# Graph attention over sorted edges, with projections, aggregation and two normalisations

A Trainium2 kernel in raw Bass, and a series of changes to it. Each change is traced through the code, then its result is given.

The kernel projects 6250 node rows to queries, keys and values, attends over 106250 edges, and then scales, adds and normalises the 49 aggregated tiles. The attention part runs 440 pairs of edge visits through a ring of 8 kv slots, as unrolled ends around a hardware loop on each compute engine. Pool copies row numbers into idx and gathers K and V rows, the vector engine multiplies, reduces and clips the scores, and ACT takes exponentials. ACT, the vector engine and Pool share the weighting of V by head, and the tensor engine supplies query rows through q_ps and accumulates weighted rows in acc, which ACT evicts to agg. Explicit semaphores order the engines against each other: s_g for gathers, s_exp, s_v and s_w for weighting, s_qx for query rows, and s_seg for the last round.

## The inputs

The reference program's inputs, by name, type and shape:

~~~text
x: float32 [6250, 512]
src: int32 [106250]
dst: int32 [106250]
L0_gnn_virt_h: float32 [1, 512]
L0_gnn_virt_edge_index: int32 [2, 1]
L0_gnn_Wq: float32 [512, 512]
L0_gnn_Wk: float32 [512, 512]
L0_gnn_Wv: float32 [512, 512]
L0_gnn_bn_gamma: float32 [512]
L0_gnn_bn_beta: float32 [512]
~~~

## The kernel

This version passes the check below. Parts that the changes do not touch are left out, as marked.

~~~python
from contextlib import ExitStack
import concourse.bass as bass
from concourse import mybir
F32 = mybir.dt.float32
BF16 = mybir.dt.bfloat16
I32 = mybir.dt.int32
F32R = mybir.dt.float32r
U32 = mybir.dt.uint32
ALU = mybir.AluOpType
ACT = mybir.ActivationFunctionType
AX = mybir.AxisListType
P = 128
N_NODES, DIM, HEADS = 6250, 512, 8
D_HEAD = DIM // HEADS
N_EDGES = 106250
TILES = -(-N_NODES // P)
ROWS = TILES * P
BLOCKS = -(-N_EDGES // P)
BLOCKS_IN = BLOCKS + 1
STAIRS = BLOCKS + TILES - 1
PAIRS = -(-STAIRS // 2)
VISITS = 2 * PAIRS
VTILES = -(-(VISITS + 1) // P)
VCOLS = VTILES * P
RING = 8
ROUNDS = PAIRS // RING
IDX_PAIRS = 2
DIGITS_AT = 36
LB_PAIRS = 2
CHUNKS = DIM // P
SKIP = 65536.0
KEEP, X_RING, FIRST_X = 36, 4, 4
LOADS = 8
SQ_RING = 7
X_SLOTS = 6
FIVE, POOL_PLACES, ACT_SCALES = 5, 35, (39, 41, 43, 45, 47)
RZ_EARLY, SCALED_EARLY, ADDED_EARLY = 40, 5, 3
XB_RING, XB_AHEAD = 4, 2
ACT_HEADS = 4
POOL_HEADS = 1
PE_HEAD, ACT_HEAD, DVE_HEAD, POOL_HEAD = 104, 152, 208, 84
BITS = 7
AGG = DIM + HEADS
KVW = 2 * DIM + HEADS
HALF = AGG // 2
X_EARLY = FIRST_X + 4 * X_SLOTS
VBODY = 2 * RING
LCOLS = VCOLS + P
MASKS = -(-(VISITS + VBODY - 2) // VBODY)
LAST_ROWS = N_NODES - (TILES - 1) * P
def wait(eng, sem, value):
    if not (isinstance(value, int) and value <= 0):
        eng.wait_ge(sem, value)
def wait_apart(eng, sem, value):
    if not isinstance(value, int):
        value = eng.snap(eng.to_reg(value))
        eng.wait_ge(sem, 1)
    wait(eng, sem, value)
def first_pass(p):
    return KEEP + p // 4 if p % 4 == 3 or p == TILES - 1 else p - p // 4
def pool_adds(p):
    return p % FIVE in (1, 3) and p < POOL_PLACES
def x_in_kv(kv, t, n=1):
    slot, first = (t - FIRST_X) // 4, (t - FIRST_X) % 4
    return kv[:, slot, :, :].rearrange("p a n -> p (a n)")[:, first * DIM:(first + n) * DIM]
def project(nc, block, xT, x, wq, wk, wv, beta, edges, dlast, xb_d, kv_d, q_d, t_d, cnt_d, lb_d, nb_d, tabs, kv, first, soft):
    src_t, bits_row, cnt_row, ident = tabs
    lb, nb, q_tile, zeros, less, eps = first
    DUOS = TILES // 2
    LAST = DUOS - 1
    LONE = TILES - 1
    SIDE = 3 * DIM // 2
    KLEFT = SIDE - DIM
    DEEP = CHUNKS // 2
    X_DUOS = 3
    with ExitStack() as ctx:
        def sb(name, shape, dt):
            return ctx.enter_context(nc.sbuf_tensor(name, shape, dt))
        def sem(name):
            return ctx.enter_context(nc.semaphore(name))
# ... lines 81 to 88 left out
        places = ctx.enter_context(nc.psum_tensor("places", [P, 4, 2 * DIM], F32))
        def spare(row, width, dt=F32, parts=P):
            flat = kv[0:parts, :, :, :].rearrange("p s a n -> p (s a n)")[:, row * KVW:row * KVW + width]
            return flat if dt is F32 else flat.bitcast(dt)
        dl, k128, ends = spare(0, BLOCKS_IN, I32), spare(1, BLOCKS_IN, I32), spare(2, BLOCKS_IN)
        below = spare(3, VCOLS)
# ... lines 95 to 118 left out
        s_xb = soft["s_xb"]
        s_wq = [sem(f"s_wq{k}") for k in range(DEEP)]
        s_wk, s_wv = sem("s_wk"), sem("s_wv")
        s_x = [sem(f"s_x{n}") for n in range(X_DUOS)]
        s_kva, s_kvb = soft["s_kva"], soft["s_kvb"]
        s_qa, s_qb, s_q, s_nb = (soft[n] for n in ("s_qa", "s_qb", "s_q", "s_nb"))
        s_lb = [soft[f"s_lb{n}"] for n in range(RING // LB_PAIRS)]
        s_mem = soft["s_mem"]
        s_prod, s_p1, s_kc = sem("s_prod"), sem("s_p1"), soft["s_kc"]
        s_sums, s_wt, s_u, s_split = sem("s_sums"), sem("s_wt"), sem("s_u"), soft["s_split"]
        s_c12, s_c21, s_c22 = sem("s_c12"), sem("s_c21"), sem("s_c22")
        s_iota, s_tab, s_digit, s_bits = sem("s_iota"), sem("s_tab"), sem("s_digit"), sem("s_bits")
        s_dl, s_rows, s_td, s_tb, s_lbd, s_bet = (soft[n] for n in ("s_dl", "s_rows", "s_td", "s_tb", "s_lbd", "s_bet"))
        s_xr, s_xbst = ([soft[f"{name}{n}"] for n in range(XB_RING)] for name in ("s_xr", "s_xbst"))
        s_visit, s_tr, s_trc, s_cnt = soft["s_visit"], sem("s_tr"), soft["s_trc"], sem("s_cnt")
        TABLE_DUO = 12
        def a_part(g, i, k):
            return x_sb[:, g % X_DUOS, i, k * DEEP:(k + 1) * DEEP, :]
        def b_part(k, j):
            return w_sb[:, k * DEEP:(k + 1) * DEEP, j * SIDE:(j + 1) * SIDE]
        def place(g, n):
            return places[:, (6 * g + n) % 4, :]
        def duo_x(g):
            return 16 * (g // X_DUOS + 1 + (g % X_DUOS == X_DUOS - 1))
        def made(g, m):
            return 1 + 7 * g + m
# ... lines 145 to 261 left out
        def _(pe):
            def product(out, left, right, fresh=True, told=True):
                for c in range(DEEP):
                    for cols in (slice(0, DIM), slice(DIM, SIDE)):
                        last = pe.matmul(out[:, cols], left[:, c, :], right[:, c, cols], start=fresh and c == 0,
                                         stop=c == DEEP - 1, skip_group_check=True)
                if told:
                    last.then_inc(s_prod, 1)
            def by_sum(g, n, k):
                pe.wait_ge(s_sums, 4 * g + k)
                wait(pe, s_wt, k if g == 0 else 0)
                product(place(g, n), s_sb[:, g % 2, k - 1, :, :], t_sb[:, k - 1, :, :])
            pe.wait_ge(s_x[X_DUOS - 1], 16)
# ... lines 275 to 280 left out
            for g in range(LAST):
# ... lines 282 to 312 left out
                pe.wait_ge(s_kc, g + 2)
                wait(pe, s_wt, 4 if g == 0 else 0)
                product(place(g, 4), a_part(g, 1, 1), t_sb[:, 3, :, :])
                pe.wait_ge(s_u, 3 * g + 1)
# ... lines 317 to 338 left out
        def _(act):
            def digits_after(n):
                return [BITS - 1 - (n - 21)] if 21 <= n < 21 + BITS else []
            def sign(b):
                act.wait_ge(s_digit, BITS - b)
                act.activation(lbits[:, b, :], digit[:, :], ACT.Identity, scale=2.0,
                               bias=minus[:, 0:1]).then_inc(s_bits, 1)
            act.wait_ge(s_prod, 2)
            act.copy(kv_a[:, :], place(-1, 5)).then_inc(s_kc, 1)
            for g in range(LAST):
                act.wait_ge(s_prod, made(g, 1))
                wait(act, s_u, 3 * (g - 1) + 1)
                act.copy(p1[:, :], place(g, 0)[:, 0:SIDE]).then_inc(s_p1, 1)
                for b in digits_after(3 * g):
                    sign(b)
                act.wait_ge(s_prod, made(g, 3))
                act.wait_ge(s_kva, 16 * (g + 1))
                act.copy(kv_a[:, 0:KLEFT], place(g, 0)[:, DIM:SIDE]).then_inc(s_kc, 1)
                for n in (3 * g + 1, 3 * g + 2):
                    for b in digits_after(n):
                        sign(b)
            act.wait_ge(s_prod, made(LAST, 1))
            act.wait_ge(s_kva, 16 * (LAST + 1))
            act.copy(kv_a[:, :], place(LAST, 0)).then_inc(s_kc, 1)
            act.wait_ge(s_kvb, 16 * LAST)
            for n in range(2):
                act.wait_ge(s_prod, made(LAST, 2 + n))
                act.copy(kv_b[:, n * DIM:(n + 1) * DIM],
                         place(LAST, 1)[:, n * DIM:(n + 1) * DIM]).then_inc(s_kc, 1)
        @block.vector
        def _(dve):
# ... lines 370 to 386 left out
            def x_sums(g):
                dve.wait_ge(s_x[g % X_DUOS], duo_x(g))
                if g > 1:
                    dve.wait_ge(s_prod, made(g - 2, 7))
                s1, s2, s3, s4 = (s_sb[:, g % 2, n, :, :] for n in range(4))
                dve.tensor_tensor(s1, a_part(g, 1, 0), a_part(g, 1, 1), ALU.add).then_inc(s_sums, 1)
                dve.wait_ge(s_sums, 4 * g + 1)
                dve.tensor_tensor(s2, s1, a_part(g, 0, 0), ALU.subtract).then_inc(s_sums, 1)
                dve.tensor_tensor(s3, a_part(g, 0, 0), a_part(g, 1, 0), ALU.subtract).then_inc(s_sums, 1)
                dve.wait_ge(s_sums, 4 * g + 2)
                dve.tensor_tensor(s4, a_part(g, 0, 1), s2, ALU.subtract).then_inc(s_sums, 1)
            def split(q, scores, n, done, stored):
                wait(dve, done, stored)
# ... lines 400 to 521 left out
            dve.wait_ge(s_prod, made(LAST, 4))
            split(q_a, place(LAST, 2)[:, 0:DIM], 2 * LAST + 1, s_qa, 16 * LAST)
            dve.wait_ge(s_prod, made(LAST, 5))
            split(q_b, place(LAST, 2)[:, DIM:2 * DIM], 2 * LAST + 2, s_qb, 16 * LAST)
            dve.wait_ge(s_prod, made(LAST, 6))
            split(q_c, place(LAST, 3)[:, 0:DIM], 2 * LAST + 3, s_qa, 0)
def attend(nc, block, kv_d, q_d, lb_d, nb_d, xb_d, tabs, agg, rz, kv, first, x_first, s_first, s_slots, soft):
    lb, nb, q_tile, zeros, less, eps = first
    src_t, bits_row, cnt_row, ident = tabs
    with ExitStack() as ctx:
        def sb(name, shape, dt):
            return ctx.enter_context(nc.sbuf_tensor(name, shape, dt))
        def ps(name, shape, dt):
            return ctx.enter_context(nc.psum_tensor(name, shape, dt))
        def sem(name):
            return ctx.enter_context(nc.semaphore(name))
        def sems(name):
            return [sem(f"{name}{s}") for s in range(RING)]
        idx = sb("idx", [P, RING, 2], I32)
        mm_sb = sb("mm_sb", [P, RING // 2, 2, 4 * P], F32R)
        raw = sb("raw", [P, RING, 2, HEADS], F32)
        idle = sb("idle", [P, 1], F32)
        acc = ps("acc", [P, 2, 2 * DIM], F32)
        mm_ps = ps("mm_ps", [P, 2, 4 * P], F32)
        q_ps = ps("q_ps", [P, 2, DIM], F32)
        s_g = [soft[f"s_g{s}"] for s in range(RING)]
        s_mul, s_red, s_clip, s_exp = sems("s_mul"), sems("s_red"), sems("s_clip"), sems("s_exp")
        s_v, s_seg = sems("s_v"), [soft[f"s_seg{s}"] for s in range(RING)]
        s_mm = [sem(f"s_mm{n}") for n in range(RING // 2)]
        s_t_first, s_w = sem("s_t_first"), sem("s_w")
        s_lb = [soft[f"s_lb{g}"] for g in range(RING // LB_PAIRS)]
        s_idx = [sem(f"s_idx{g}") for g in range(RING // IDX_PAIRS)]
        s_nb, s_q = soft["s_nb"], soft["s_q"]
        s_qx, s_evc, s_evict = (soft[n] for n in ("s_qx", "s_evc", "s_evict"))
        s_rz = soft["s_rz_early"]
        POOL_LAG, GATHER_LAG = 5, 6
        LOOKAHEAD, LAG = 4, 3
        def pipeline(eng, step, head):
            for q in range(-LOOKAHEAD, RING):
                step(q, q % RING, 1 + q // RING)
            with nc.Fori(1, ROUNDS - 1, engines=[eng.engine], head_slot={eng.engine: head}) as i:
                for s in range(RING):
                    step(i * RING + s, s, i + 1)
            for q in range((ROUNDS - 1) * RING, PAIRS + LAG):
                step(q, q % RING, q // RING + 1)
        def there(q):
            return not isinstance(q, int) or 0 <= q < PAIRS
        def unsignalled(q):
            return not isinstance(q, int) or q < PAIRS - RING
        def at(s, fills, ahead):
            return (s + ahead) % RING, fills + (s + ahead) // RING
        def follow(eng, tiles):
            now, before = eng.alloc_register("mask_now"), eng.alloc_register("mask_before")
            regs = [eng.alloc_register(f"tile_{n}") for n in range(tiles)]
            for r in (now, *regs):
                eng.reg_mov(r, 0)
            def fetch(mask):
                eng.reg_mov(before, now)
                if not isinstance(mask, int) or mask < MASKS:
                    eng.reg_load(now, bits_row[0:1, bass.ds(mask, 1)])
            def bit(k, earlier=False):
                mask = eng.snap(before if earlier else now, min_val=0, max_val=2 ** VBODY - 1)
                return (mask >> k) & 1
            fetch(0)
            return regs, fetch, bit
# ... lines 587 to 589 left out
        def heads(ap):
            return ap.rearrange("p a (h d) -> p a h d", d=D_HEAD)
        def weigh(eng, s, first, n):
            v = heads(kv[:, s, :, DIM:2 * DIM])[:, :, first:first + n, :]
            w = kv[:, s, :, 2 * DIM + first:2 * DIM + first + n].unsqueeze(3).broadcast_to([P, 2, n, D_HEAD])
            return eng.tensor_tensor(v, v, w, ALU.mult)
        @block.sync
        def _(sp):
            def load(t):
                sp.dma_start(q_tile[:, bass.ds(t % 2, 1), :].rearrange("p a n -> p (a n)"),
                             q_d[bass.ds(t * P, P), :]).then_inc(s_q, 16)
            sp.wait_ge(soft["s_tb"], 48)
            sp.wait_ge(soft["s_qa"], 16 * (TILES // 2 + 1))
            sp.wait_ge(soft["s_qb"], 16 * (TILES // 2))
            with sp.Fori(2, TILES) as t:
                used = sp.value_load(cnt_row[0:1, bass.ds(t - 2, 1)], min_val=1, max_val=VISITS)
                wait_apart(sp, s_qx, (used + 1) >> 1)
                sp.wait_ge(s_q, 16 * t)
                load(t)
            for t in range(FIRST_X):
                sp.dma_start(x_first[:, t, :], xb_d[t * P:(t + 1) * P, :]).then_inc(s_first, 16)
            for s in range(X_SLOTS):
                t = FIRST_X + 4 * s
                sp.wait_ge(s_seg[s], 1)
                sp.dma_start(x_in_kv(kv, t, 4).rearrange("p (t n) -> p t n", n=DIM),
                             xb_d[t * P:(t + 4) * P, :].rearrange("(t p) n -> p t n", p=P)).then_inc(s_slots, 16)
        @block.gpsimd
        def _(pool):
            def index(q, s, fills):
                last = s + IDX_PAIRS - 1
                wait_apart(pool, s_g[last], 32 * (fills - 1))
                pool.tensor_copy(idx[:, s:last + 1, :].rearrange("p a n -> p (a n)"),
                                 src_t[:, bass.ds(2 * q, 2 * IDX_PAIRS)]).then_inc(s_idx[s // IDX_PAIRS], 1)
            def gather(q, s, fills, u):
                if u == 0:
                    if s % IDX_PAIRS == 0:
                        wait_apart(pool, s_idx[s // IDX_PAIRS], fills)
                pool.indirect_dma_start(kv[:, s, u, 0:2 * DIM], None, kv_d,
                                        bass.IndirectOffsetOnAxis(idx[:, s, u:u + 1], 0),
                                        bounds_check=N_NODES - 1, oob_is_err=False
                                        ).then_inc(s_g[s], 16)
            def step(q, s, fills):
                p = q - POOL_LAG
                sp, fp = at(s, fills, -POOL_LAG)
                if there(q):
                    wait_apart(pool, s_w, q + 1 - GATHER_LAG)
                if there(q):
                    gather(q, s, fills, 0)
                if there(q + 2) and s % IDX_PAIRS == IDX_PAIRS - 2:
                    index(q + 2, *at(s, fills, 2))
                if there(q):
                    gather(q, s, fills, 1)
                if s % 2 and there(p):
                    wait_apart(pool, s_exp[sp], fp)
                    weigh(pool, sp, HEADS - POOL_HEADS, POOL_HEADS).then_inc(s_v[sp], 1)
            pool.wait_ge(soft["s_trc"], 1)
            index(0, 0, 1)
            pool.wait_ge(soft["s_kva"], 16 * (TILES // 2 + 1))
            pool.wait_ge(soft["s_kvb"], 16 * (TILES // 2 + 1))
            for s in range(RING):
                step(s, s, 1)
            with nc.Fori(1, ROUNDS, engines=[pool.engine], head_slot={pool.engine: POOL_HEAD}) as i:
                for s in range(RING):
                    step(i * RING + s, s, i + 1)
            for q in range(ROUNDS * RING, PAIRS + POOL_LAG):
                step(q, q % RING, q // RING + 1)
        @block.vector
        def _(dve):
            def ready(value):
                return value if isinstance(value, int) else dve.snap(dve.to_reg(value))
            def step(q, s, fills):
                (s1, f1), (s2, f2) = at(s, fills, -1), at(s, fills, -2)
                gathered, rows_of_q = ready(32 * fills), ready(q + 1)
                if there(q):
                    dve.wait_ge(s_g[s], gathered)
                    dve.wait_ge(s_qx, rows_of_q)
                    k = kv[:, s, :, 0:DIM]
                    dve.tensor_tensor(k, q_ps[:, :, :], k,
                                      ALU.mult).then_inc(s_mul[s], 1)
                if there(q - 1):
                    dve.wait_ge(s_red[s1], f1)
                    dve.tensor_scalar(raw[:, s1, :, :], raw[:, s1, :, :], -5.0, 5.0, ALU.max,
                                      ALU.min).then_inc(s_clip[s1], 1)
                if there(q - 2):
                    dve.wait_ge(s_exp[s2], f2)
                    weigh(dve, s2, ACT_HEADS, HEADS - ACT_HEADS - (POOL_HEADS if s % 2 == 0 else 0)).then_inc(s_w, 1)
                if there(q):
                    dve.wait_ge(s_mul[s], fills)
                    dve.tensor_reduce(raw[:, s, :, :], heads(kv[:, s, :, 0:DIM]), AX.X,
                                      ALU.add).then_inc(s_red[s], 1)
            pipeline(dve, step, DVE_HEAD)
            early = slice(0, RZ_EARLY)
            dve.wait_ge(s_evc, RZ_EARLY)
            dve.tensor_scalar(rz[:, early, :], agg[:, early, DIM:AGG], 1e-6, None, ALU.add).then_inc(s_rz, 1)
            dve.wait_ge(s_rz, 1)
            dve.reciprocal(rz[:, early, :], rz[:, early, :]).then_inc(s_rz, 1)
            dve.wait_ge(s_rz, 2)
            for t in [first_pass(p) for p in range(TILES) if not pool_adds(p)][:SCALED_EARLY]:
                r = rz[:, t, :].unsqueeze(2).broadcast_to([P, HEADS, D_HEAD])
                v = agg[:, t, 0:DIM].rearrange("p (h d) -> p h d", d=D_HEAD)
                dve.tensor_tensor(v, v, r, ALU.mult).then_inc(s_rz, 1)
        @block.scalar
        def _(act):
            act.wait_ge(soft["s_visit"], 4)
            act.wait_ge(soft["s_xb"], TILES)
            for n in range(XB_RING):
                act.wait_ge(soft[f"s_xbst{n}"], 16 * len(range(n, TILES, XB_RING)))
            act.memzero(idle[:, :]).then_inc(s_evict, 2)
            def bits_of(q, s):
                act.dma_start(lb[0:BITS + 1, s:s + LB_PAIRS, :].rearrange("b a n -> b (a n)"),
                              lb_d[:, bass.ds(q * 2 * P, LB_PAIRS * 2 * P)]).then_inc(s_lb[s // LB_PAIRS], 16)
            (tile_reg,), fetch, bit = follow(act, 1)
            def evict(t):
                par = t % 2
                both = acc[:, bass.ds(par, 1), DIM - HALF:DIM + HALF]
                act.copy(agg[:, bass.ds(t, 1), :], both).then_inc(s_evc, 1)
                wait_apart(act, s_evc, t + 1)
                act.mul(both.bitcast(U32), both.bitcast(U32), 0.0).then_inc(s_evict, 1)
            def weighed(s, u, h):
                v = kv[:, s, u, DIM + h * D_HEAD:DIM + (h + 1) * D_HEAD]
                return act.activation(v, v, ACT.Copy, scale=kv[:, s, u, 2 * DIM + h:2 * DIM + h + 1])
            def step(q, s, fills):
                e, a = q - LAG, q + 3
                se, fe = at(s, fills, -LAG)
                sa, fa = at(s, fills, 3)
                if s % 2 and there(a):
                    if isinstance(a, int) and a == 0:
                        act.wait_ge(s_t_first, 1)
                    else:
                        act.wait_ge(s_qx, q + 2)
                    act.activation(mm_sb[:, sa // 2, :, :], mm_ps[:, :, :], ACT.Relu,
                                   bias=less[:, 0:1]).then_inc(s_mm[sa // 2], 1)
                if there(q):
                    act.wait_ge(s_clip[s], fills)
                    act.activation(kv[:, s, :, 2 * DIM:KVW], raw[:, s, :, :], ACT.Exp).then_inc(s_exp[s], 1)
                    act.wait_ge(s_exp[s], fills)
                    for u in range(2):
                        for h in range(ACT_HEADS):
                            last = weighed(s, u, h)
                    last.then_inc(s_v[s], 1)
                if not isinstance(q, int) or q >= 0 and there(q + RING):
                    if s % LB_PAIRS == 0:
                        bits_of(q + RING, s)
                if there(e):
                    t0 = act.snap(tile_reg, min_val=0, max_val=TILES - 1)
                    over = act.snap(sum(bit((2 * (s - LAG) + n + VBODY - 2) % VBODY,
                                            earlier=2 * (s - LAG) + n + VBODY - 2 < VBODY) for n in (1, 2)),
                                    min_val=0, max_val=2)
                    with act.If(over > 0):
                        if unsignalled(e):
                            act.wait_ge(s_qx, q + 2)
                        else:
                            act.wait_ge(s_seg[se], 1)
                        evict(t0)
                        with act.If(over > 1):
                            evict((t0 + 1).with_bounds(min_val=1, max_val=TILES - 1))
                    act.reg_mov(tile_reg, t0 + over)
                if s == RING - 1:
                    fetch(q // RING + 2 if isinstance(q, int) else fills + 1)
            pipeline(act, step, ACT_HEAD)
        @block.tensor
        def _(pe):
            PLACES = RING
# ... lines 753 to 761 left out
                                  stop=True)
            pe.wait_ge(s_nb, 16)
            def step(q, s, fills):
                a, b, c = q + 4, q + 1, q - 2
                (sa, fa), (sb_, fb), (sc, fc) = at(s, fills, 4), at(s, fills, 1), at(s, fills, -2)
                if there(b):
                    tiles = []
                    for u in range(2):
                        v = 2 * sb_ + u
                        tile = pe.snap(pe.snap(tile_regs[(v - 1) % PLACES], min_val=0, max_val=TILES - 1)
                                       + bit(2 * s + u), min_val=0, max_val=TILES - 1)
                        pe.reg_mov(tile_regs[v % PLACES], tile)
                        tiles.append(tile)
                    multiplied = fills if isinstance(fills, int) else pe.to_reg(fills)
                    pe.wait_ge(s_mm[sb_ // 2], fb)
                    pe.wait_ge(s_q, 16 * (tiles[1] + 1))
                    for u in range(2):
                        for n in range(2):
                            part_q = q_tile[:, bass.ds(tiles[u] % 2, 1), n * DIM:(n + 1) * DIM].bitcast(F32R)
                            last = pe.matmul(q_ps[:, u, :], one_hot(sb_, u, 1), part_q, start=(n == 0),
                                             stop=(n == 1))
                            if u == n == 0 and there(q):
                                last._wait_ge(s_mul[s], multiplied)
                    last.then_inc(s_qx, 1)
                if isinstance(q, int) and q == 0:
                    clear()
                if there(c):
                    tiles = [pe.snap(tile_regs[(2 * sc + u) % PLACES], min_val=0, max_val=TILES - 1)
                             for u in range(2)]
                    pe.wait_ge(s_v[sc], (1 if sc % 2 else 2) * fc)
                    pe.wait_ge(s_w, c + 1)
                    pe.wait_ge(s_evict, tiles[1] + 1)
                    for u in range(2):
                        par = tiles[u] % 2
                        m = one_hot(sc, u, 0).bitcast(F32)
                        for n in range(2):
                            last = pe.matmul(acc[:, bass.ds(par, 1), DIM - (1 - n) * HALF:DIM + n * HALF], m,
                                             kv[:, sc, u, DIM + n * HALF:DIM + (n + 1) * HALF],
                                             start=False, stop=True, skip_group_check=True)
                    if not unsignalled(c):
                        last.then_inc(s_seg[sc], 1)
                if s % 2 == 0 and there(a):
                    pe.wait_ge(s_lb[sa // LB_PAIRS], 16 * fa)
                    m1, f1 = at(s, fills, 2)
                    wait(pe, s_mm[m1 // 2], f1)
                    for n in range(4):
                        pe.matmul(mm_ps[:, 0, n * P:(n + 1) * P], lb[:, sa + n // 2, n % 2 * P:(n % 2 + 1) * P],
                                  nb[:, :], start=True, stop=True)
                    last = pe.matmul(mm_ps[:, 1, :], nb[:, :], lb[:, sa:sa + 2, :], start=True, stop=True)
                    if isinstance(a, int) and a == 0:
                        last.then_inc(s_t_first, 1)
                if s == RING - 1:
                    fetch(q // RING + 2 if isinstance(q, int) else fills + 1)
            pipeline(pe, step, PE_HEAD)
def normalise(nc, block, xb_d, gamma, out, ident, agg, rz, kv, first, x_first, s_first, s_slots, soft):
    with ExitStack() as ctx:
        def sb(name, shape, dt):
            return ctx.enter_context(nc.sbuf_tensor(name, shape, dt))
        def sem(name):
            return ctx.enter_context(nc.semaphore(name))
# ... lines 822 to 830 left out
        banks = ctx.enter_context(nc.psum_tensor("banks", [P, 8, DIM], F32))
        SCALED, Y_BANKS = 4, 7
        rz_ps, mean_ps, var_ps = banks[:, 5, 0:TILES * HEADS], banks[:, 6, :], banks[:, 7, :]
        amp_ps = var_ps
        s_ld = [sem(f"s_ld{n}") for n in range(LOADS)]
        s_gam, s_one, s_rz, s_scale, s_ascale, s_hd, s_hp, s_pre, s_sum = (
            sem("s_gam"), sem("s_one"), sem("s_rz"), sem("s_scale"), sem("s_ascale"), sem("s_hd"), sem("s_hp"),
            sem("s_pre"), sem("s_sum"))
        s_d, s_sq, s_sqp, s_var, s_amp = sem("s_d"), sem("s_sq"), sem("s_sqp"), sem("s_var"), sem("s_amp")
        s_y, s_yx, s_pa, s_pv, s_st, s_mv, s_std = (sem("s_y"), sem("s_yx"), sem("s_pa"), sem("s_pv"), sem("s_st"),
                                                    sem("s_mv"), sem("s_std"))
        s_rs, s_sh, s_o, s_out = sem("s_rs"), sem("s_sh"), sem("s_o"), sem("s_out")
        ENDS = (3, *range(8, TILES - 5, FIVE), TILES - 2, TILES)
        GROUPS = len(ENDS)
        again = range(KEEP, TILES - X_RING)
        def row(t):
            return agg[:, t, 0:DIM]
        def by_head(ap):
            return ap.rearrange("p (h d) -> p h d", d=D_HEAD)
        def x_tile(t, last=False):
            n = t if t < KEEP else t - KEEP if last and t in again else KEEP + (t - KEEP) % X_RING
            if n < FIRST_X:
                return x_first[:, n, :]
            return x_in_kv(kv, n) if n < KEEP else x_sb[:, n - KEEP, :]
        def loaded(t, last=False):
            if t < FIRST_X:
# ... lines 857 to 859 left out
            in_order = [first_pass(p) for p in range(TILES) if first_pass(p) >= X_EARLY]
            n = len(in_order) + t - KEEP if last and t in again else in_order.index(t)
            return s_ld[n % LOADS], 16 * (n // LOADS + 1)
        def act_bank(k):
            return banks[:, 4 if k % 2 else 7, :]
        def group(g):
            return slice(ENDS[g - 1] if g else 0, ENDS[g])
        def group_of(t):
            return sum(t >= end for end in ENDS)
        def added(p):
            return (s_hp if pool_adds(p) else s_hd), sum(pool_adds(n) == pool_adds(p) for n in range(p + 1))
        pres = [p for p in range(POOL_PLACES - POOL_PLACES % FIVE)
                if p % FIVE == 3 or p % FIVE == 2 and p // FIVE % 2]
        AFTER = 7
        def in_pre(p):
            return p in pres or p + 2 in pres
        def sums_before_pre(k):
            return sum(not in_pre(n) for n in range(pres[k] + AFTER + 1)) + k + 1
# ... lines 878 to 882 left out
        def on_pe(t):
            return t % FIVE not in (2, 4)
        def lines_on_pe(t):
            return sum(on_pe(n) for n in range(t + 1))
        def bank(t):
            return (lines_on_pe(t) - 1) % Y_BANKS
        def line(t):
            return banks[:, bank(t), :] if on_pe(t) else row(t)
        def weights(t):
            return ones_last if t == TILES - 1 else ones
        @block.sync
        def _(sp):
            def load(t, last=False):
                done, value = loaded(t, last)
                wait(sp, done, value - 16)
                sp.dma_start(x_tile(t, last), xb_d[t * P:(t + 1) * P, :]).then_inc(done, 16)
            for p in range(TILES):
                t = first_pass(p)
                if t >= KEEP + X_RING:
                    sp.wait_ge(*added(next(n for n in range(TILES) if first_pass(n) == t - X_RING)))
                if t >= X_EARLY:
                    load(t)
                if p == TILES // 2:
                    sp.dma_start(gam[:, :], gamma.broadcast_to([P, DIM])).then_inc(s_gam, 16)
            for t in range(TILES):
                sp.wait_ge(s_o, t + 1)
                sp.dma_start(out[t * P:(t + 1) * P, :], row(t)).then_inc(s_out, 16)
                if t + KEEP in again:
                    load(t + KEEP, True)
            sp.wait_ge(s_out, 16 * TILES)
        @block.gpsimd
        def _(pool):
            pool.wait_ge(soft[f"s_seg{(PAIRS - 1) % RING}"], 1)
            pool.memset(ones[:, :], 1.0 / N_NODES)
            pool.memset(ones_last[:, :], 1.0 / N_NODES).then_inc(s_one, 1)
            pool.wait_ge(s_one, 1)
            pool.affine_select(out=ones_last[:, :], in_=ones_last[:, :], compare_op=ALU.is_ge, fill=0.0,
                               base=LAST_ROWS - 1, pattern=[[0, P]], channel_multiplier=-1).then_inc(s_one, 1)
            n = 0
            for p in range(TILES):
                t = first_pass(p)
                if pool_adds(p):
                    n += 1
                    pool.wait_ge(s_ascale, n)
                    pool.wait_ge(*loaded(t))
                    pool.tensor_tensor(row(t), row(t), x_tile(t), ALU.add).then_inc(s_hp, 1)
                if p in pres:
                    k = pres.index(p)
                    pool.wait_ge(*added(p))
                    if k >= SQ_RING:
                        pool.wait_ge(s_sum, sums_before_pre(k - SQ_RING))
                    pool.tensor_tensor(sq[:, k % SQ_RING, :], row(first_pass(p - 2)), row(t), ALU.add).then_inc(s_pre, 1)
            for t in range(TILES - 1):
                if t % FIVE not in (2, 4):
                    continue
                a, b = sq[:, (t - 1) % SQ_RING, :], sq[:, t % SQ_RING, :]
                pool.wait_ge(s_sq, t + 1)
                pool.tensor_tensor(a, a, b, ALU.add).then_inc(s_sqp, 1)
            pool.wait_ge(s_amp, 4)
            n = 0
            for t in range(TILES):
                if on_pe(t):
                    continue
                n += 1
                pool.tensor_tensor(row(t), row(t), amp[:, :], ALU.mult).then_inc(s_pa, 1)
                pool.wait_ge(*loaded(t, True))
                pool.wait_ge(s_pa, n)
                pool.tensor_tensor(row(t), row(t), x_tile(t, True), ALU.add).then_inc(s_pv, 1)
        @block.tensor
        def _(pe):
            pe.wait_ge(s_one, 2)
            for p in range(TILES):
                t = first_pass(p)
                if not in_pre(p):
                    pe.wait_ge(*added(p))
                    pe.matmul(mean_ps, weights(t)[:, :], row(t), start=p == 0,
                              stop=p == TILES - 1).then_inc(s_sum, 1)
                if p - AFTER in pres:
                    k = pres.index(p - AFTER)
                    pe.wait_ge(s_pre, k + 1)
                    pe.matmul(mean_ps, ones[:, :], sq[:, k % SQ_RING, :], start=False,
                              stop=False).then_inc(s_sum, 1)
            def squares(t):
                pe.matmul(var_ps, weights(t)[:, :], sq[:, t % SQ_RING, :], start=t == 0,
                          stop=t == TILES - 1).then_inc(s_var, 1)
            n = 0
            for t in range(TILES):
                if t % FIVE == 0 or t == TILES - 1:
                    pe.wait_ge(s_sq, t + 1)
                    squares(t)
                elif t % FIVE in (2, 4):
                    n += 1
                    pe.wait_ge(s_sqp, n)
                    squares(t - 1)
            def add_x(t):
                pe.wait_ge(*loaded(t, True))
                n = lines_on_pe(t)
                if n > Y_BANKS:
                    pe.wait_ge(s_o, [u for u in range(TILES) if on_pe(u)][n - 1 - Y_BANKS] + 1)
                pe.matmul(line(t), ident[:, :], x_tile(t, True), start=True, stop=False)
            lines = [t for t in range(TILES) if on_pe(t)]
            for t in lines[:Y_BANKS]:
                add_x(t)
            for n, t in enumerate(lines):
                if Y_BANKS <= n + 1 < len(lines):
                    add_x(lines[n + 1])
                pe.wait_ge(s_y, n + 1)
                pe.matmul(line(t), ident[:, :], row(t), start=False, stop=True).then_inc(s_yx, 1)
        @block.scalar
        def _(act):
            act.wait_ge(soft["s_rz_early"], 2)
            for p in range(TILES):
                t = first_pass(p)
                if not pool_adds(p) and p not in ACT_SCALES:
                    continue
                if t >= RZ_EARLY:
                    act.wait_ge(s_rz, 2)
                scaled = row(t)
                if p in ACT_SCALES:
                    k = ACT_SCALES.index(p)
                    scaled = act_bank(k)
                    if k > 1:
                        act.wait_ge(*added(ACT_SCALES[k - 2]))
                    else:
                        act.wait_ge(soft["s_evict"], TILES + 2)
                for h in range(HEADS):
                    head = slice(h * D_HEAD, (h + 1) * D_HEAD)
                    last = act.activation(scaled[:, head], agg[:, t, head], ACT.Copy, scale=rz[:, t, h:h + 1])
                last.then_inc(s_ascale, 1)
            act.activation(std[:, 0:1], eps[:, 0:1], ACT.Sqrt)
            for t in range(TILES):
                act.wait_ge(s_d, t + 1)
                if t >= SQ_RING:
                    act.wait_ge(*squares_used(t - SQ_RING))
                act.activation(sq[:, t % SQ_RING, :], row(t), ACT.Square).then_inc(s_sq, 1)
            act.wait_ge(s_var, 3 * (TILES // FIVE) + 3)
            act.activation(amp[:, :], var_ps, ACT.Sqrt, bias=eps[:, 0:1]).then_inc(s_amp, 1)
            def root(g):
                act.wait_ge(s_mv, ENDS[g])
                act.activation(std[:, group(g)], mv[:, group(g), 1], ACT.Sqrt, bias=eps[:, 0:1]).then_inc(s_std, 1)
            def norm(t):
                act.wait_ge(s_sh, group_of(t) + 1)
                act.activation(row(t), line(t), ACT.Identity, scale=mv[:, t, 1:2],
                               bias=shift[:, t:t + 1]).then_inc(s_o, 1)
            root(0)
            for g in range(GROUPS):
                for t in range(TILES):
                    if group_of(t) == g:
                        norm(t)
                if g + 1 < GROUPS:
                    root(g + 1)
        @block.vector
        def _(dve):
# ... lines 1036 to 1053 left out
            def scale(n):
                t = first_pass(to_scale[n])
                r = rz_ps[:, t * HEADS:(t + 1) * HEADS]
                dve.tensor_tensor(by_head(banks[:, n % SCALED, :]), by_head(row(t)),
                                  r.unsqueeze(2).broadcast_to([P, HEADS, D_HEAD]), ALU.mult).then_inc(s_scale, 1)
            dve.wait_ge(soft["s_rz_early"], 2 + SCALED_EARLY)
            for p in ready[ADDED_EARLY:]:
# ... lines 1061 to 1083 left out
            def times_amp(t):
                dve.tensor_tensor(row(t), row(t), amp_ps, ALU.mult).then_inc(s_y, 1)
            def moments(t):
                if on_pe(t):
                    dve.wait_ge(s_yx, lines_on_pe(t))
                else:
                    dve.wait_ge(s_pv, t + 1 - lines_on_pe(t))
                dve.bn_stats(stats[:, t, :], line(t)).then_inc(s_st, 1)
# ... lines 1092 to 1101 left out
            for t in range(TILES + 6):
                g = ENDS.index(t - 5) if t - 5 in ENDS else None
                if t < TILES and on_pe(t):
                    times_amp(t)
                if t == 0:
# ... lines 1107 to 1115 left out
def program(nc, xT, x, wq, wk, wv, gamma, beta, edges, dlast, out):
    kv_d = nc.dram_tensor("kv_d", (ROWS, 2 * DIM), F32, kind="Internal").ap()
    q_d = nc.dram_tensor("q_d", (ROWS, 2 * DIM), F32, kind="Internal").ap()
    t_d = nc.dram_tensor("t_d", (VCOLS,), I32, kind="Internal").ap()
    xb_d = nc.dram_tensor("xb_d", (ROWS, DIM), F32, kind="Internal").ap()
    lb_d = nc.dram_tensor("lb_d", (BITS + 1, VCOLS * P), BF16, kind="Internal").ap()
    nb_d = nc.dram_tensor("nb_d", (BITS + 1, P), BF16, kind="Internal").ap()
    cnt_d = nc.dram_tensor("cnt_d", (64,), I32, kind="Internal").ap()
    with ExitStack() as ctx:
        def sb(name, shape, dt):
            return ctx.enter_context(nc.sbuf_tensor(name, shape, dt))
        soft = {name: ctx.enter_context(nc.semaphore(name)) for name in (
            "s_dl", "s_rows", "s_td", "s_tb", "s_lbd", "s_bet", *(f"s_xr{n}" for n in range(XB_RING)),
            *(f"s_xbst{n}" for n in range(XB_RING)), *(f"s_g{n}" for n in range(RING)))}
        soft.update((name, ctx.enter_context(nc.semaphore(name))) for name in (
            "s_kva", "s_kvb", "s_qa", "s_qb", "s_q", "s_nb", "s_mem", "s_kc", "s_split", "s_visit", "s_trc", "s_xb",
            "s_qx", "s_evc", "s_evict", "s_rz_early", *(f"s_seg{n}" for n in range(RING)), *(f"s_lb{n}" for n in range(RING // LB_PAIRS))))
        tabs = (sb("src_t", [P, VCOLS], I32),
                sb("bits_row", [1, MASKS], I32),
# ... lines 1135 to 1145 left out
        agg = sb("agg", [P, TILES, AGG], F32)
        rz = sb("rz", [P, TILES, HEADS], F32)
        x_first = sb("x_first", [P, FIRST_X, DIM], F32)
        s_first, s_slots = (ctx.enter_context(nc.semaphore(name)) for name in ("s_first", "s_slots"))
        attend(nc, block, kv_d, q_d, lb_d, nb_d, xb_d, tabs, agg, rz, kv, first, x_first, s_first, s_slots, soft)
        normalise(nc, block, xb_d, gamma, out, tabs[-1], agg, rz, kv, first, x_first, s_first, s_slots, soft)
def kernel(**inputs):
    import numpy as np
    import concourse.bacc as bacc
    from concourse.bass_utils import run_bass_kernel_spmd
    x = np.zeros((ROWS, DIM), np.float32)
# ... lines 1157 to 1175 left out
    for name, a in arrays.items():
        aps[name] = nc.dram_tensor(f"in_{name}", a.shape, mybir.dt.from_np(a.dtype), kind="ExternalInput").ap()
    out = nc.dram_tensor("out_rows", (ROWS, DIM), F32, kind="ExternalOutput").ap()
# ... lines 1179 to 1182 left out
~~~

## The check

Each version is built for the chip and then run in the instruction-level simulator with its race detector on. The run must end, and the outputs must be finite and agree with the reference within bounds. A version can fail by a data race (a PSUM bank conflict among them), a semaphore race, a deadlock, NaN or inf, wrong values, a read of memory that it has not written, or a refusal by the build. The simulator fills memory that was never written with NaN and refuses most reads of bytes that still belong to an earlier tile.

## Change 1, to the kernel above

~~~diff
--- before.py
+++ after.py
@@ -629,8 +629,6 @@
                                         bounds_check=N_NODES - 1, oob_is_err=False
                                         ).then_inc(s_g[s], 16)
             def step(q, s, fills):
-                p = q - POOL_LAG
-                sp, fp = at(s, fills, -POOL_LAG)
                 if there(q):
                     wait_apart(pool, s_w, q + 1 - GATHER_LAG)
                 if there(q):
@@ -639,19 +637,16 @@
                     index(q + 2, *at(s, fills, 2))
                 if there(q):
                     gather(q, s, fills, 1)
-                if s % 2 and there(p):
-                    wait_apart(pool, s_exp[sp], fp)
-                    weigh(pool, sp, HEADS - POOL_HEADS, POOL_HEADS).then_inc(s_v[sp], 1)
             pool.wait_ge(soft["s_trc"], 1)
             index(0, 0, 1)
             pool.wait_ge(soft["s_kva"], 16 * (TILES // 2 + 1))
             pool.wait_ge(soft["s_kvb"], 16 * (TILES // 2 + 1))
             for s in range(RING):
                 step(s, s, 1)
-            with nc.Fori(1, ROUNDS, engines=[pool.engine], head_slot={pool.engine: POOL_HEAD}) as i:
+            with nc.Fori(1, ROUNDS - 1, engines=[pool.engine], head_slot={pool.engine: POOL_HEAD}) as i:
                 for s in range(RING):
                     step(i * RING + s, s, i + 1)
-            for q in range(ROUNDS * RING, PAIRS + POOL_LAG):
+            for q in range((ROUNDS - 1) * RING, PAIRS):
                 step(q, q % RING, q // RING + 1)
         @block.vector
         def _(dve):
@@ -672,7 +667,7 @@
                                       ALU.min).then_inc(s_clip[s1], 1)
                 if there(q - 2):
                     dve.wait_ge(s_exp[s2], f2)
-                    weigh(dve, s2, ACT_HEADS, HEADS - ACT_HEADS - (POOL_HEADS if s % 2 == 0 else 0)).then_inc(s_w, 1)
+                    weigh(dve, s2, ACT_HEADS, HEADS - ACT_HEADS).then_inc(s_w, 1)
                 if there(q):
                     dve.wait_ge(s_mul[s], fills)
                     dve.tensor_reduce(raw[:, s, :, :], heads(kv[:, s, :, 0:DIM]), AX.X,
@@ -788,7 +783,7 @@
                 if there(c):
                     tiles = [pe.snap(tile_regs[(2 * sc + u) % PLACES], min_val=0, max_val=TILES - 1)
                              for u in range(2)]
-                    pe.wait_ge(s_v[sc], (1 if sc % 2 else 2) * fc)
+                    pe.wait_ge(s_v[sc], fc)
                     pe.wait_ge(s_w, c + 1)
                     pe.wait_ge(s_evict, tiles[1] + 1)
                     for u in range(2):
~~~

The change removes the Pool engine's share of the weighting, gives that head to the vector engine for every pair, ends Pool's loop one round earlier and its tail at `PAIRS`, and lowers the tensor engine's wait on s_v to fc. Two things are to be checked: whether s_v[sc] at fc and s_w at c + 1 together cover every head's write to kv, and whether Pool's new bounds still issue every gather and index exactly once.

ACT weighs heads 0 to 3 of both `u` and executes one `last.then_inc(s_v[s], 1)` per fill, after its own wait on `s_exp[s]`. The vector engine now weighs `HEADS - ACT_HEADS` = 4 heads from head 4, in every slot, and adds one to `s_w` per pair in pair order. After fc fills `s_v[sc]` is fc, and `s_w` at c + 1 includes pair c. The two waits therefore cover heads 0 to 3, heads 4 to 7 and the exponentials.

`PAIRS` is 440 and `ROUNDS` 55. Pool's unrolled round issues pairs 0 to 7, the loop 8 to 431, the tail 432 to 439, with two gathers each. `index` runs for 0 and then for `q + 2` at each even q up to 436, which makes 220 copies, 55 per `s_idx`.

Before gathering pair q, Pool waits for `s_w` at q - 5. The vector engine gives that in step q - 4, after `s_qx` reached q - 3. The tensor engine raised it behind the accumulation of pair q - 8, so the slot is free.

Verdict: it passes the check.

Result: the version passed the check.

## Change 2, to the kernel above

~~~diff
--- before.py
+++ after.py
@@ -548,13 +548,13 @@
         s_mul, s_red, s_clip, s_exp = sems("s_mul"), sems("s_red"), sems("s_clip"), sems("s_exp")
         s_v, s_seg = sems("s_v"), [soft[f"s_seg{s}"] for s in range(RING)]
         s_mm = [sem(f"s_mm{n}") for n in range(RING // 2)]
-        s_t_first, s_w = sem("s_t_first"), sem("s_w")
+        s_t_first = sem("s_t_first")
         s_lb = [soft[f"s_lb{g}"] for g in range(RING // LB_PAIRS)]
         s_idx = [sem(f"s_idx{g}") for g in range(RING // IDX_PAIRS)]
         s_nb, s_q = soft["s_nb"], soft["s_q"]
         s_qx, s_evc, s_evict = (soft[n] for n in ("s_qx", "s_evc", "s_evict"))
         s_rz = soft["s_rz_early"]
-        POOL_LAG, GATHER_LAG = 5, 6
+        POOL_LAG = 5
         LOOKAHEAD, LAG = 4, 3
         def pipeline(eng, step, head):
             for q in range(-LOOKAHEAD, RING):
@@ -624,6 +624,7 @@
                 if u == 0:
                     if s % IDX_PAIRS == 0:
                         wait_apart(pool, s_idx[s // IDX_PAIRS], fills)
+                    wait_apart(pool, s_qx, q + 5 - RING)
                 pool.indirect_dma_start(kv[:, s, u, 0:2 * DIM], None, kv_d,
                                         bass.IndirectOffsetOnAxis(idx[:, s, u:u + 1], 0),
                                         bounds_check=N_NODES - 1, oob_is_err=False
@@ -631,8 +632,6 @@
             def step(q, s, fills):
                 p = q - POOL_LAG
                 sp, fp = at(s, fills, -POOL_LAG)
-                if there(q):
-                    wait_apart(pool, s_w, q + 1 - GATHER_LAG)
                 if there(q):
                     gather(q, s, fills, 0)
                 if there(q + 2) and s % IDX_PAIRS == IDX_PAIRS - 2:
@@ -672,7 +671,7 @@
                                       ALU.min).then_inc(s_clip[s1], 1)
                 if there(q - 2):
                     dve.wait_ge(s_exp[s2], f2)
-                    weigh(dve, s2, ACT_HEADS, HEADS - ACT_HEADS - (POOL_HEADS if s % 2 == 0 else 0)).then_inc(s_w, 1)
+                    weigh(dve, s2, ACT_HEADS, HEADS - ACT_HEADS - (POOL_HEADS if s % 2 == 0 else 0)).then_inc(s_v[s2], 1)
                 if there(q):
                     dve.wait_ge(s_mul[s], fills)
                     dve.tensor_reduce(raw[:, s, :, :], heads(kv[:, s, :, 0:DIM]), AX.X,
@@ -788,8 +787,7 @@
                 if there(c):
                     tiles = [pe.snap(tile_regs[(2 * sc + u) % PLACES], min_val=0, max_val=TILES - 1)
                              for u in range(2)]
-                    pe.wait_ge(s_v[sc], (1 if sc % 2 else 2) * fc)
-                    pe.wait_ge(s_w, c + 1)
+                    pe.wait_ge(s_v[sc], (2 if sc % 2 else 3) * fc)
                     pe.wait_ge(s_evict, tiles[1] + 1)
                     for u in range(2):
                         par = tiles[u] % 2
~~~

The change drops s_w, counts the vector engine's weighting on s_v instead, and holds each gather with a wait on s_qx in place of s_w. Two things are to be checked: whether s_qx at q + 5 - RING implies that every access to the previous pair in that kv slot has finished, and whether each fill adds exactly two or three to s_v[sc] as the tensor engine expects.

The tensor engine raises `s_qx` to q - 3 in its step q - 5, with the query matmuls of pair q - 4. Its step q - 6 held the accumulating matmuls for `c` = q - 8, the previous pair in the slot. The Trainium skill's TensorE page states that MATMULs start and complete in program order, so those reads of kv are over. They themselves waited for all weighting of pair q - 8, which follows its multiply, reduce and exponential.

The first query matmul of step q - 5 also waited for `s_mul` of pair q - 5, hence for its two gathers. `index` at step q asks `s_g[last]` about that same pair, so both counts are already in when it asks.

In an even slot each fill of `s_v` gets one from ACT, one from Pool's `weigh` and one from the vector engine: three. In an odd slot Pool adds nothing: two. The next fill cannot add early, because its gather waits for the accumulation. `(2 if sc % 2 else 3) * fc` is exact.

Verdict: it passes the check.

Result: the version passed the check.

## Change 3, on top of change 2

~~~diff
--- before.py
+++ after.py
@@ -24,7 +24,7 @@
 VCOLS = VTILES * P
 RING = 8
 ROUNDS = PAIRS // RING
-IDX_PAIRS = 2
+IDX_PAIRS = 4
 DIGITS_AT = 36
 LB_PAIRS = 2
 CHUNKS = DIM // P
~~~

The change raises IDX_PAIRS from 2 to 4, so each index call copies the row numbers of four pairs and two s_idx semaphores remain. Two things are to be checked: whether all four slots' earlier gathers are known to have finished reading idx before index overwrites it, and whether every gather follows the s_idx increment of the copy that filled its slot.

`index` is now called at s = 2 and s = 6, and waits only on `s_g[last]`, with last = s + 3 of its own slot group. In the loop's first trip, at q = 10, it refills slots 4 to 7 and asks about `s_g[7]`, that is pair 7. The gather just before waited for `s_qx` at 7, which implies the multiply of pair 5. The gathers of pairs 0 to 5 are known to be done, but not those of pair 7.

Inside the loop the value is no int, so `wait_apart` first executes `eng.wait_ge(sem, 1)`. Pair 7 has two gathers in flight, each adding 16 to `s_g[7]`, and nothing orders their completions. Either can satisfy a wait for 1, which is a semaphore race. A chip would pass this stage unharmed, since the following wait holds Pool until 32.

Slot 6 is also overwritten with no awaited count for pair 6, but that copy comes after the wait. For `s_idx`, each group's copy precedes its gathers, and the gather at `s % IDX_PAIRS == 0` waits for it.

Verdict: it fails with a semaphore race.

Result: the version failed with a semaphore race.

~~~text
SemaphoreRace: Pool (I-3040) waits for semaphore $121 s_g7 >= 1, which can be met by Pool (I-2977) (incremented it to 16) and also by Pool (I-2980) (incremented it to 32): on hardware the wait may pass after either.
~~~

## Change 4, on top of change 1

~~~diff
--- before.py
+++ after.py
@@ -783,7 +783,7 @@
                 if there(c):
                     tiles = [pe.snap(tile_regs[(2 * sc + u) % PLACES], min_val=0, max_val=TILES - 1)
                              for u in range(2)]
-                    pe.wait_ge(s_v[sc], fc)
+                    pe.wait_ge(s_v[sc], (1 if sc % 2 else 2) * fc)
                     pe.wait_ge(s_w, c + 1)
                     pe.wait_ge(s_evict, tiles[1] + 1)
                     for u in range(2):
~~~

The change makes the tensor engine wait for s_v[sc] to reach 2 * fc in even slots and fc in odd ones, instead of fc in all. Two things are to be checked: whether the engines that increment s_v[sc] supply that count in each fill of an even slot, and whether s_w at c + 1 covers the vector engine's heads before kv is read.

In the version it starts from, ACT's `last.then_inc(s_v[s], 1)` is the only increment of `s_v`, one per fill, and Pool weighs nothing. At `c` = 0 the tensor engine, in its step 2, now asks `s_v[0]` for 2 while fill 1 supplies 1. `s_w` at c + 1 = 1 does cover the vector engine's heads 4 to 7, but that wait stands behind the first.

The second increment of `s_v[0]` belongs to pair 8. Before stopping, the tensor engine issued query matmuls for pairs 0 to 3, so `s_qx` stands at 4. ACT in step 3 executes `act.wait_ge(s_qx, q + 2)`, a wait for 5, and stops before pair 3. The vector engine in step 4 needs `rows_of_q` = 5 and stops with pairs 0 and 1 weighed, so `s_w` is 2. Pool needs `s_w` at 3 to gather pair 8.

`s_qx` becomes 5 only in the tensor engine's step 3, behind the wait on `s_v[0]`. The circle is closed.

Verdict: it deadlocks.

Result: the version deadlocked.

~~~text
DeadlockException: Deadlock detected!
simulate(): machine quiescent with 19 timeline(s) still parked — deadlock:
  core 0 I-2881: parked on SemWait { wait: SyncWait { sync_type: semaphore, id: 134, ant_name: Some("s_qx"), wait_mode: sem_ge_reg, wait_value: None, wait_reg: Some("SP_SP_tmp_2874_snap_2876") }, receive_overhead_ns: 0 }
  core 0 I-3257: parked on SemWait { wait: SyncWait { sync_type: semaphore, id: 134, ant_name: Some("s_qx"), wait_mode: sem_ge_imm, wait_value: Some(5), wait_reg: None }, receive_overhead_ns: 7 }
  core 0 I-3259: parked on DeviceAcquire { device: Engine { engine: DVE, component: WAIT_STAGE }, role: OTHER, parts: DeviceParts { mask: 65535, mode: 0 } }
  core 0 I-3261: parked on DeviceAcquire { device: Engine { engine: DVE, component: WAIT_STAGE }, role: OTHER, parts: DeviceParts { mask: 65535, mode: 0 } }
[cut]
~~~

## Change 5, on top of change 1

This one passes the check and is taken as given; a later change starts from it.

~~~diff
--- before.py
+++ after.py
@@ -554,7 +554,7 @@
         s_nb, s_q = soft["s_nb"], soft["s_q"]
         s_qx, s_evc, s_evict = (soft[n] for n in ("s_qx", "s_evc", "s_evict"))
         s_rz = soft["s_rz_early"]
-        POOL_LAG, GATHER_LAG = 5, 6
+        GATHER_LAG = 6
         LOOKAHEAD, LAG = 4, 3
         def pipeline(eng, step, head):
             for q in range(-LOOKAHEAD, RING):
~~~

## Change 6, on top of change 5

~~~diff
--- before.py
+++ after.py
@@ -24,7 +24,7 @@
 VCOLS = VTILES * P
 RING = 8
 ROUNDS = PAIRS // RING
-IDX_PAIRS = 2
+IDX_PAIRS = 4
 DIGITS_AT = 36
 LB_PAIRS = 2
 CHUNKS = DIM // P
~~~

The change raises IDX_PAIRS from 2 to 4, so one index call fills idx for four pairs, and the gathers stay held by s_w. Two things are to be checked: whether the waits on s_w and s_g[last] together show that all four slots' earlier gathers have finished reading idx, and whether each gather follows the s_idx increment for its group.

At q = 10, the loop's first trip with s = 2, Pool has waited for `s_w` at 5. The vector engine reaches 5 in its step 6, after waiting for `s_g[6]`, so the gathers of pairs 0 to 6 have landed. `index` then refills slots 4 to 7 with `last` = 7. Slots 4, 5 and 6 are covered by `s_w`; slot 7, pair 7, rests on `s_g[7]` alone.

In the loop `32 * (fills - 1)` is not an int, so `wait_apart` begins with `eng.wait_ge(sem, 1)`. The two gathers of pair 7 each add 16 to `s_g[7]`, and the Trainium skill's DMA page states that nothing orders DMAs across the engines. Either gather can lift the count past 1, so that wait names no single event: a semaphore race. On a chip it would do no harm, because the next wait demands 32. The earlier call at q = 6 has an int value and waits for 32 at once.

The `s_idx` place holds: the copies for slots 4 to 7 are issued at s = 2, and the gather at s = 4 waits for their increment.

Verdict: it fails with a semaphore race.

Result: the version failed with a semaphore race.

~~~text
SemaphoreRace: Pool (I-3029) waits for semaphore $121 s_g7 >= 1, which can be met by Pool (I-2973) (incremented it to 16) and also by Pool (I-2976) (incremented it to 32): on hardware the wait may pass after either.
~~~

## Change 7, to the kernel above

~~~diff
--- before.py
+++ after.py
@@ -648,10 +648,10 @@
             pool.wait_ge(soft["s_kvb"], 16 * (TILES // 2 + 1))
             for s in range(RING):
                 step(s, s, 1)
-            with nc.Fori(1, ROUNDS, engines=[pool.engine], head_slot={pool.engine: POOL_HEAD}) as i:
+            with nc.Fori(1, ROUNDS - 1, engines=[pool.engine], head_slot={pool.engine: POOL_HEAD}) as i:
                 for s in range(RING):
                     step(i * RING + s, s, i + 1)
-            for q in range(ROUNDS * RING, PAIRS + POOL_LAG):
+            for q in range((ROUNDS - 1) * RING, PAIRS):
                 step(q, q % RING, q // RING + 1)
         @block.vector
         def _(dve):
~~~

The change ends Pool's hardware loop one round earlier and unrolls the rest up to PAIRS rather than PAIRS + POOL_LAG, with Pool's weigh kept. Two things are to be checked: whether every even-slot pair still receives its Pool weigh and the matching s_v increment, and whether each gather and index is issued exactly once across the loop and the tail.

Pool weighs pair `p = q - POOL_LAG`, five behind q, in odd steps only. With `PAIRS` = 440 the tail now ends at q = 439, whose p is 434, in slot 2. Pairs 436 and 438, in slots 4 and 6, have their turns at q = 441 and 443, which no longer exist. ACT adds 55 to `s_v[4]` over the 55 fills and Pool only 54, so it ends at 109. Gathers and indices are complete: pairs 0 to 7, 8 to 431 and 432 to 439 once each, with index copies for 0, 2, up to 438.

For `c` = 436, fc is 55, and the tensor engine waits for `2 * fc` = 110 on `s_v[4]`. Pool has gone on to `normalise`, where it waits for `s_seg[7]`. That semaphore is raised by the tensor engine's matmuls for pair 439, behind its own wait. SP stops at `s_seg[4]`, and any eviction by ACT for pair 436 or later waits for an `s_seg` raised behind the same place.

Head 7 of pairs 436 and 438 is also left unweighted, since the vector engine takes three heads in even slots. The accumulation that would read it is never reached.

Verdict: it deadlocks.

Result: the version deadlocked.

~~~text
DeadlockException: Deadlock detected!
simulate(): machine quiescent with 10 timeline(s) still parked — deadlock:
  The program has branches, so an instruction said to be still to come may never run.
  Core 0: PE is stuck at I-8237 (EventSemaphore, just before kernel.py:798): s_v4 (Sem209) is 109 and must be >= 110. Everything found on this core that adds to it has run; ACT I-5176 (Activation, kernel.py:710) is the last in program order.
  Core 0: DVE is stuck at I-9487 (EventSemaphore, just before kernel.py:1048): s_evc (Sem135) is 48 and must be >= 49. ACT I-5686 (TensorCopy, kernel.py:705) would add 1, but comes 2 instructions after I-10169, where ACT is stuck; 1 more instruction would add to it.
[cut]
~~~
